# A change to a kernel

A Trainium2 kernel in raw Bass. Each change is traced through the code before it is run; then its result is given, and at the end why.

## The reference

~~~python
import numpy as np
import jax
import jax.numpy as jnp
def _softmax(x, axis=-1):
    return jax.nn.softmax(x, axis=axis)
def _gelu(x):
    return jax.nn.gelu(x, approximate=True)
def _silu(x):
    return jax.nn.silu(x)
def _sigmoid(x):
    return jax.nn.sigmoid(x)
def _layernorm(x, axis=-1, eps=1e-05):
    m = jnp.mean(x, axis=axis, keepdims=True)
    v = jnp.var(x, axis=axis, keepdims=True)
    return (x - m) / jnp.sqrt(v + eps)
def _scatter_add(tgt, idx, src, axis=0):
    return tgt.at[idx].add(src)
def _segment_sum(src, seg, n):
    return jax.ops.segment_sum(src, seg, n)
kernel_name = 'mk_macaron_d1_jaxref_r8_b718cc'
def setup_inputs(seed: int=0):
    np.random.seed(seed)
    _w = jnp.asarray
    def _L0_attn_setup():
        import jax, jax.numpy as jnp
        import numpy as np
        import math
        D_MODEL = 128
        N_HEADS = 16
        D_HEAD = D_MODEL // N_HEADS
        MAX_SEQ_LEN = 256
        BASE = 10000.0
        def _rope_tables(L):
            pos = jnp.arange(L, dtype=jnp.float32)[:, None]
            freqs = jnp.exp(-math.log(BASE) * jnp.arange(0, D_HEAD, 2, dtype=jnp.float32) / D_HEAD)
            angles = pos * freqs
            return (jnp.sin(angles), jnp.cos(angles))
        def _apply_rope(x, sin, cos):
            s = sin[None, :, None, :]
            c = cos[None, :, None, :]
            x_even, x_odd = (x[..., ::2], x[..., 1::2])
            rot_even = x_even * c - x_odd * s
            rot_odd = x_even * s + x_odd * c
            return jnp.stack([rot_even, rot_odd], axis=-1).reshape(x.shape)
        key = jax.random.key(seed)
        k0, k1, k2, k3, k4 = jax.random.split(key, 5)
        B, L = (2, 256)
        scale = 1.0 / math.sqrt(D_MODEL)
        return {'x': jax.random.normal(k0, (B, L, D_MODEL), dtype=jnp.float32), 'W_q': jax.random.normal(k1, (D_MODEL, D_MODEL), dtype=jnp.float32) * scale, 'W_k': jax.random.normal(k2, (D_MODEL, D_MODEL), dtype=jnp.float32) * scale, 'W_v': jax.random.normal(k3, (D_MODEL, D_MODEL), dtype=jnp.float32) * scale, 'W_o': jax.random.normal(k4, (D_MODEL, D_MODEL), dtype=jnp.float32) * scale}
    _L0_attn_in = _L0_attn_setup()
    def _L0_ffn_setup():
        import jax, jax.numpy as jnp
        import numpy as np
        B, S, H, F, E = (1, 256, 128, 256, 8)
        def _swiglu(x, wg, wu, wd):
            return jax.nn.silu(x @ wg.T) * (x @ wu.T) @ wd.T
        key = jax.random.key(seed)
        ks = jax.random.split(key, 8)
        sc = 1.0 / np.sqrt(H)
        scf = 1.0 / np.sqrt(F)
        return {'hidden_states': jax.random.normal(ks[0], (B, S, H), jnp.float32), 'gate_w': jax.random.normal(ks[1], (E, H), jnp.float32) * sc, 'shared_gate': jax.random.normal(ks[2], (F, H), jnp.float32) * sc, 'shared_up': jax.random.normal(ks[3], (F, H), jnp.float32) * sc, 'shared_down': jax.random.normal(ks[4], (H, F), jnp.float32) * scf, 'r_gate': jax.random.normal(ks[5], (E, F, H), jnp.float32) * sc, 'r_up': jax.random.normal(ks[6], (E, F, H), jnp.float32) * sc, 'r_down': jax.random.normal(ks[7], (E, H, F), jnp.float32) * scf}
    _L0_ffn_in = _L0_ffn_setup()
    _d = {'L0_attn_x': _L0_attn_in['x'], 'L0_attn_W_q': _L0_attn_in['W_q'], 'L0_attn_W_k': _L0_attn_in['W_k'], 'L0_attn_W_v': _L0_attn_in['W_v'], 'L0_attn_W_o': _L0_attn_in['W_o'], 'L0_ffn_gate_w': _L0_ffn_in['gate_w'], 'L0_ffn_shared_gate': _L0_ffn_in['shared_gate'], 'L0_ffn_shared_up': _L0_ffn_in['shared_up'], 'L0_ffn_shared_down': _L0_ffn_in['shared_down'], 'L0_ffn_r_gate': _L0_ffn_in['r_gate'], 'L0_ffn_r_up': _L0_ffn_in['r_up'], 'L0_ffn_r_down': _L0_ffn_in['r_down']}
    _x0 = _d['L0_attn_x']
    _d['L0_attn_x'] = jax.random.normal(jax.random.fold_in(jax.random.key(seed), 1), (8, 256, 128), dtype=_x0.dtype)
    del _x0
    return _d
def reference(L0_attn_x, L0_attn_W_q, L0_attn_W_k, L0_attn_W_v, L0_attn_W_o, L0_ffn_gate_w, L0_ffn_shared_gate, L0_ffn_shared_up, L0_ffn_shared_down, L0_ffn_r_gate, L0_ffn_r_up, L0_ffn_r_down):
    def _L0_attn_ref(x, W_q, W_k, W_v, W_o):
        import jax, jax.numpy as jnp
        import numpy as np
        import math
        D_MODEL = 128
        N_HEADS = 16
        D_HEAD = D_MODEL // N_HEADS
        MAX_SEQ_LEN = 256
        BASE = 10000.0
        def _rope_tables(L):
            pos = jnp.arange(L, dtype=jnp.float32)[:, None]
            freqs = jnp.exp(-math.log(BASE) * jnp.arange(0, D_HEAD, 2, dtype=jnp.float32) / D_HEAD)
            angles = pos * freqs
            return (jnp.sin(angles), jnp.cos(angles))
        def _apply_rope(x, sin, cos):
            s = sin[None, :, None, :]
            c = cos[None, :, None, :]
            x_even, x_odd = (x[..., ::2], x[..., 1::2])
            rot_even = x_even * c - x_odd * s
            rot_odd = x_even * s + x_odd * c
            return jnp.stack([rot_even, rot_odd], axis=-1).reshape(x.shape)
        B, L, _ = x.shape
        sin, cos = _rope_tables(L)
        q = (x @ W_q.T).reshape(B, L, N_HEADS, D_HEAD)
        k = (x @ W_k.T).reshape(B, L, N_HEADS, D_HEAD)
        v = (x @ W_v.T).reshape(B, L, N_HEADS, D_HEAD)
        q = _apply_rope(q, sin, cos)
        k = _apply_rope(k, sin, cos)
        scores = jnp.einsum('blhd,bshd->bhls', q, k) / math.sqrt(D_HEAD)
        weights = jax.nn.softmax(scores, axis=-1)
        out = jnp.einsum('bhls,bshd->blhd', weights, v).reshape(B, L, D_MODEL)
        return out @ W_o.T
    def _L0_ffn_ref(hidden_states, gate_w, shared_gate, shared_up, shared_down, r_gate, r_up, r_down):
        import jax, jax.numpy as jnp
        import numpy as np
        B, S, H, F, E = (1, 256, 128, 256, 8)
        def _swiglu(x, wg, wu, wd):
            return jax.nn.silu(x @ wg.T) * (x @ wu.T) @ wd.T
        b, s, h = hidden_states.shape
        x = hidden_states.reshape(-1, h)
        shared_out = _swiglu(x, shared_gate, shared_up, shared_down)
        logits = x @ gate_w.T
        top_id = jnp.argmax(logits, axis=-1)
        score = jax.nn.sigmoid(jnp.max(logits, axis=-1))
        xs = x * score[:, None]
        def body(acc, ws):
            wg, wu, wd, e = ws
            xe = jnp.where((top_id == e)[:, None], xs, 0.0)
            return (acc + _swiglu(xe, wg, wu, wd), None)
        acc0 = jnp.zeros_like(x)
        routed_out, _ = jax.lax.scan(body, acc0, (r_gate, r_up, r_down, jnp.arange(E)))
        return (shared_out + routed_out).reshape(b, s, h)
    x = L0_attn_x
    x = x + 0.5 * _L0_ffn_ref(_layernorm(x, axis=-1), L0_ffn_gate_w, L0_ffn_shared_gate, L0_ffn_shared_up, L0_ffn_shared_down, L0_ffn_r_gate, L0_ffn_r_up, L0_ffn_r_down)
    x = x + _L0_attn_ref(_layernorm(x, axis=-1), L0_attn_W_q, L0_attn_W_k, L0_attn_W_v, L0_attn_W_o)
    x = x + 0.5 * _L0_ffn_ref(_layernorm(x, axis=-1), L0_ffn_gate_w, L0_ffn_shared_gate, L0_ffn_shared_up, L0_ffn_shared_down, L0_ffn_r_gate, L0_ffn_r_up, L0_ffn_r_down)
    return x
_drawn_inputs = setup_inputs
def setup_inputs(seed=0):
    import zlib
    import numpy as np
    out = dict(_drawn_inputs(seed))
    spreads = {}
    factors = {}
    for name, (base, spread) in spreads.items():
        noise = np.random.default_rng([zlib.crc32(name.encode()), seed]).standard_normal(out[name].shape)
        drawn = base * np.exp(spread * noise) if base else spread * noise
        out[name] = jnp.asarray(drawn.astype(out[name].dtype))
    for name, factor in factors.items():
        out[name] = (out[name] * factor).astype(out[name].dtype)
    return out
~~~

## The kernel

This version passes the check below. Parts that the changes do not touch are left out, as marked.

~~~python
from contextlib import ExitStack
import concourse.bass as bass
from concourse import mybir
from concourse.alu_op_type import AluOpType as ALU
import numpy as np
ACT = mybir.ActivationFunctionType
AX = mybir.AxisListType
F32 = mybir.dt.float32
BF16 = mybir.dt.bfloat16
I32 = mybir.dt.int32
U32 = mybir.dt.uint32
P = 128
D = 128
B, L = 8, 256
H, DH = 16, 8
F = 256
E = 8
N = B * L
TILES = N // P
CHUNK = 4
CHUNKS = TILES // CHUNK
# ... lines 22 to 35 left out
QUADS = H // 4
def build(nc, x_in, wqkv_in, wo_in, wgate_in, shgu_in, shdn_in, rgu_in, rdn_in, tab_in, tabb_in, out):
    ctx = ExitStack()
    with ctx:
        def sb(name, shape, dt):
            return ctx.enter_context(nc.sbuf_tensor(name, shape, dt))
        def sem(name):
            return ctx.enter_context(nc.semaphore(name))
# ... lines 44 to 47 left out
        wo = sb("wo", [D, D], F32)
        wgate = sb("wgate", [D, E], F32)
        shgu = sb("shgu", [D, 2 * F], F32)
# ... lines 51 to 54 left out
        tabb = sb("tabb", [P, TABB_COLS], BF16)
# ... lines 56 to 69 left out
        identb = tabb[:, 0:P]
        upper = tabb[:, P:2 * P]
        onesb = tabb[:, 2 * P:3 * P]
# ... lines 73 to 123 left out
        parts = [sb(f"parts{u}", [P, 2, 2, 2, H // 2, KROWS], BF16) for u in range(2)]
        qkT = [sb(f"qkT{u}", [P, 2, 2, H // 4, L], BF16) for u in range(2)]
        vstage = sb("vstage", [P, 2, 2, D], F32)
        vx = [sb(f"vx{u}", [P, 2, H, 32], F32) for u in range(2)]
        negmax = sb("negmax", [P, 2, 2, H], F32)
        mrem = sb("mrem", [P, 2, H // 2], F32)
# ... lines 130 to 133 left out
        oT = sb("oT", [D, L], F32)
        bank = [ctx.enter_context(nc.psum_tensor(f"bank{i}", [P, 512], F32)) for i in range(8)]
        work, sbank, stbank, pvbank = bank[0:2], bank[2:4], bank[4:7], bank[7]
        gate_bank, up_bank, down_bank, rank_bank = bank[4:6], bank[6:8], bank[1], bank[2]
        gT_bank, gu_bank, hT_bank, ry_bank = bank[4:6], bank[6:8], bank[3], bank[2]
        logits_bank = ((bank[3], bank[7]), (bank[3], bank[0]))
# ... lines 140 to 143 left out
        def turned_bank(n, c):
            return bank[2 * n + c % 2]
        x_loaded = sems("x_loaded", CHUNKS)
# ... lines 147 to 150 left out
        xT_filled, xT_copied = sem("xT_filled"), sem("xT_copied")
# ... lines 152 to 163 left out
        uses = ["qkv0", "qkv1", "mb", "back", "oT", "wo", "ma", "xT"]
        lag = dict(qkv0=2, qkv1=2, back=-1, mb=0, oT=-1, wo=-1, ma=1, xT=3)
        filled = {n: sem("filled_" + n) for n in uses}
        emptied = {n: sem("emptied_" + n) for n in uses}
# ... lines 168 to 171 left out
        st_filled, exp_done, pv_done, pv_copied = sem("st_filled"), sem("exp_done"), sem("pv_done"), sem("pv_copied")
# ... lines 173 to 183 left out
        HH = H // 2
# ... lines 185 to 189 left out
        class Turn:
            def __init__(self, i):
                self.i, self.u, self.v = i, i % 2, 1 - i % 2
                has = lambda k: 0 <= i + k < B
                self.e, self.m, self.pr, self.nx, self.nx2, self.f = (has(k) for k in (0, 1, 2, 3, 4, -1))
            def unit(self, n):
                k = n + H - HH + AHEAD
                b, half, k = (self.i + k // H, k % H // HH, k % HH)
                return (b, half, k) if 0 <= b < B else None
            def early(self, late):
                c = self.i - late - (B - CHUNKS)
                return c if 0 <= c < CHUNKS - 1 else None
        def work_of(name):
            return work[uses.index(name) % 2]
        def st_bank(i, h):
            return (H * i + h) % 3
        def attention(turn):
            for i in range(-2, B + 1):
# ... lines 208 to 213 left out
        def _(sp):
            def turn_rows(b, half, t):
                u, s = b % 2, slice(t * P, (t + 1) * P)
                sp.wait_ge(part3, 2 * b + t + 1)
                if b >= 2:
                    sp.wait_ge(st_filled, H * (b - 2) + HH * (half + 1))
# ... lines 220 to 230 left out
            sp.dma_start(tabb[:], tabb_in).then_inc(tab_loaded, 16)
            sp.dma_start(wgate[:], wgate_in).then_inc(gate_loaded, 16)
            for c in range(1, CHUNKS):
                sp.dma_start(x[:, c * CHUNK:(c + 1) * CHUNK, :], xv[c]).then_inc(x_loaded[c], 16)
            sp.dma_start(shgu[:], shgu_in).then_inc(shw_loaded, 16)
# ... lines 236 to 241 left out
            sp.dma_start(wo[:], wo_in).then_inc(aw_loaded, 16)
            for n in range(2):
# ... lines 244 to 262 left out
                if n == 0:
                    attention_rows(range(1, B))
# ... lines 265 to 270 left out
        def _(pool):
# ... lines 272 to 276 left out
            def ffn_rstd(n, c):
                pool.wait_ge(ln_stats, n * CHUNKS + c + 1)
# ... lines 279 to 302 left out
            for c in range(CHUNKS):
# ... lines 304 to 308 left out
            for u in range(2):
                v5 = vx[u][:].rearrange("p t (f s g) c -> p (t f) s g c", f=2, s=2)
                for s_ in range(2):
                    g.memset(v5[:, :, s_, :, 16 + s_:17 + s_], 1.0).then_inc(consts_set, 1)
                for t in range(2):
                    g.memset(part_at(u, t, 1, slice(MCOL, MCOL + 3)), 1.0).then_inc(consts_set, 1)
            def turn(T, piece=None):
                i, u, v = T.i, T.u, T.v
                def split_max(b, half):
                    w, h0 = b % 2, half * HH
                    pool.wait_ge(s_reduced, H * b + HH * half + HH)
                    m = negmax[:, w, :, h0:h0 + HH]
                    mc = [parts[w][:, :, half, 0, :, MCOL + k] for k in range(3)]
                    st.link(g.tensor_copy(mc[0], m))
                    st.link(g.tensor_tensor(mrem[:], m, mc[0], ALU.subtract))
                    st.link(g.tensor_copy(mc[1], mrem[:]))
                    g.tensor_tensor(mc[2], mrem[:], mc[1], ALU.subtract).then_inc(m_split, 1)
                def clear_max_parts():
                    pool.wait_ge(filled["mb"], i + 1)
                    for t in range(2):
                        g.memset(part_at(u, t, 0, slice(MCOL, MCOL + 3)), 0.0)
                def rotate(t):
                    pool.wait_ge(roped, 2 * (i + 2) + t + 1)
                    g.tensor_tensor(rot[:, t, :], rc[:, t, :], rs[:, t, :], ALU.add).then_inc(rotated, 1)
                def remainder(t):
                    pool.wait_ge(part1, 2 * (i + 2) + t + 1)
                    for q in range(2):
                        cols = slice(q * D, (q + 1) * D)
                        ins = g.tensor_tensor(by_half(rem[:, t, cols]), by_half(rot[:, t, cols]), part_at(u, t, q, slice(2 * DH, 3 * DH)), ALU.subtract)
                    ins.then_inc(rem_ready, 1)
                def third(t):
                    pool.wait_ge(part2, 2 * (i + 2) + t + 1)
                    for q, at in ((0, 3), (1, 0)):
                        ins = g.tensor_tensor(
                            part_at(u, t, q, slice(at * DH, (at + 1) * DH)), by_half(rem[:, t, q * D:(q + 1) * D]),
                            part_at(u, t, q, slice(5 * DH, 6 * DH)), ALU.subtract)
                    ins.then_inc(part3, 1)
                def values(t):
                    vs = vstage[:, v, t, :].rearrange("p (f s g d) -> p f s g d", f=2, s=2, g=4)
                    vd = vx[v][:, t].rearrange("p (f s g) c -> p f s g c", f=2, s=2)
                    for k in range(2):
                        ins = g.tensor_copy(vd[:, :, k, :, k * DH:(k + 1) * DH], vs[:, :, k])
                    if t == 1:
                        ins.then_inc(vx_ready, 1)
                def inverse_std():
                    pool.wait_ge(a_stats, i + 4)
                    st.link(g.tensor_scalar_add(rstd2[:, v, :], meanvar2[:, v, :, 1], EPS))
                    g.tensor_tensor(rstd2[:, v, :], rstd2[:, v, :], neghalf[:, 0:2], ALU.pow).then_inc(a_rstd, 1)
                def normalise_rows(t):
                    pool.wait_ge(a_rstd, i + 4)
                    g.tensor_scalar(xn2[:, v, t, :], x[:, 2 * (i + 3) + t, :], meanvar2[:, v, t, 0:1], rstd2[:, v, t:t + 1],
                                    ALU.subtract, ALU.mult).then_inc(a_xn, 1)
# ... lines 361 to 367 stand in the diff
                    inverse_std()
                    return
                if i == -2:
                    return
                if i == -1:
                    rotate(0)
                    rotate(1)
                    remainder(0)
                    remainder(1)
                    third(0)
                    third(1)
                    spread_values()
                    split_max(0, 0)
                    inverse_std()
                    normalise_rows(0)
                    normalise_rows(1)
                    return
                if T.e:
                    split_max(i, 1)
                if T.pr:
                    rotate(0)
                    rotate(1)
                    clear_max_parts()
                if T.nx:
                    inverse_std()
                if T.pr:
                    remainder(0)
                if T.nx:
                    normalise_rows(0)
                if T.pr:
                    remainder(1)
                if T.nx:
                    normalise_rows(1)
                if T.pr:
                    third(0)
                if T.m:
                    split_max(i + 1, 0)
                if T.pr:
                    third(1)
                if T.m:
                    spread_values()
                if T.early(0) is not None:
                    ffn_rstd(1, T.early(0))
            def beside_routed(j):
                if j == 13:
                    turn(Turn(-3), "deviation")
                if j == 15:
                    turn(Turn(-2), "deviation")
            scatter_results(0)
            attention(turn)
            scatter(1, 0, range(BEFORE_RSTD))
            ffn_rstd(1, CHUNKS - 1)
# ... lines 420 to 423 left out
        def _(act):
            a = nc.scalar
            def copy_chunk(n, c):
                act.wait_ge(xT_filled, n * CHUNKS + c + 1)
                a.copy(xnT[:, c * 512:(c + 1) * 512], turned_bank(n, c)[:]).then_inc(xT_copied, 1)
# ... lines 429 to 435 left out
            def silu(n, c):
                act.wait_ge(sg_filled, n * CHUNKS + c + 1)
                if n * CHUNKS + c:
                    act.wait_ge(sh_ready, n * CHUNKS + c)
                for k in range(2):
                    ins = a.activation(sgate[:, k, :], gate_bank[k][:], ACT.Silu)
                    ins.then_inc(ssilu, 1)
            def ffn(n):
                if n == 0:
                    copy_chunk(n, 0)
                    copy_chunk(n, 1)
                    tanh(n, 0)
                    copy_chunk(n, 2)
                    copy_chunk(n, 3)
                    scale(n, 0, range(FIRST[0]))
                    tanh(n, 1)
                    silu(n, 0)
                    scale(n, 1, range(FIRST[0], 10))
                    silu(n, 1)
                    scale(n, 1, range(10, TILES))
                    silu(n, 2)
                else:
                    scale(n, 0, range(HELD, FIRST[1]))
                    silu(n, 1)
                    copy_chunk(n, CHUNKS - 1)
                    tanh(n, 1)
                    silu(n, 2)
                    scale(n, 1, range(FIRST[1], TILES))
                silu(n, 3)
                r = n * SLOT_TILES
                def copy_gT(j):
                    act.wait_ge(gT_filled, r + j + 1)
                    a.copy(xgT[:, j % 2, :], gT_bank[j % 2][:, 0:P]).then_inc(gT_copied, 1)
                def turn(j, u, has):
                    if has(1):
                        act.wait_ge(gu_filled, r + j + 2)
                        if r + j + 1 >= 2:
                            act.wait_ge(rh_ready, r + j)
                        a.activation(rsg[:, 1 - u, :], gu_bank[1 - u][:, 0:F], ACT.Silu).then_inc(rsilu, 1)
                    if has(3):
                        copy_gT(j + 3)
                    if has(0):
                        act.wait_ge(hT_filled, r + j + 1)
                        if r + j >= 2:
                            act.wait_ge(ry_filled, r + j - 1)
                        a.copy(rhT[:, u, :, :].rearrange("p k s -> p (k s)"), hT_bank[:, 0:2 * P]).then_inc(hT_copied, 1)
                    if n == 0 and j >= 21 and j < 23:
                        attention_turn(Turn(-2), j - 21)
                copy_gT(0)
                copy_gT(1)
                routed(turn)
            def attention_turn(T, piece=None):
                i, u, v = T.i, T.u, T.v
# ... lines 489 to 495 stand in the diff
                    act.wait_ge(filled[name], seq + 1)
                    a.copy(qkT[w][:, half, 0].rearrange("p r s -> p (r s)"), work_of(name)[:].bitcast(BF16)).then_inc(emptied[name], 1)
                def part(t, rows, src, into, ready, done):
                    act.wait_ge(ready, 2 * (i + 2) + t + 1)
                    if ready is rotated and i >= 0:
                        act.wait_ge(filled["mb"], i + 1)
                    for q in range(2):
                        part_of = by_half(src[:, t, q * D:(q + 1) * D])
                        dst = part_at(u, t, q, slice(0, MCOL)).rearrange("p f h (s d) -> p f h s d", s=6)[:, :, :, into[q], :]
                        ins = a.copy(dst, part_of.unsqueeze(3).to_broadcast([P, 2, HH, rows, DH]))
                    ins.then_inc(done, 1)
                def copy_turned():
                    act.wait_ge(filled["xT"], i + 4)
                    a.copy(xnT2[:, v, :], work_of("xT")[:, 0:L]).then_inc(emptied["xT"], 1)
                first = lambda t: part(t, 3, rot, (slice(0, 6, 2), slice(1, 4)), rotated, part1)
                second = lambda t: part(t, 2, rem, (slice(1, 6, 4), slice(4, 6)), rem_ready, part2)
                if piece is not None:
                    first(piece)
                    return
                if i == -2:
                    second(0)
                    second(1)
                    copy_turned()
                    return
                for n in range(H):
                    if T.e:
                        exponentials(n)
# ... lines 523 to 529 stand in the diff
                    if n == 4 and T.pr:
                        first(0)
                    if n == 6 and T.pr:
                        first(1)
                    if n == 7 and T.pr:
                        second(0)
                    if n == (8 if i == -1 else 9) and T.pr:
                        second(1)
                    if n == 8 and T.f:
                        act.wait_ge(filled["oT"], i)
# ... lines 540 to 546 stand in the diff
                    if i == B and n == 0:
                        a.activation(table_use[:, 2:3], neghalf[:, 0:1], ACT.Silu)
                        scale(1, 0, range(HELD))
            act.wait_ge(consts_set, 2)
            a.activation(table_use[:, 0:1], neghalf[:, 0:1], ACT.Silu)
            for u in range(2):
                a.copy(parts[u][:].bitcast(F32).rearrange("p t f q h c -> p (t f q h c)"), zero[:].to_broadcast([P, 2048])).then_inc(buffers_cleared, 1)
            ffn(0)
            attention(attention_turn)
            ffn(1)
        @block.vector
        def _(dve):
            v_ = nc.vector
            st = Steps(dve, dve_step)
            def normalise(o_, x_, mv, r_):
                return v_.tensor_scalar(o_, x_, mv, r_, ALU.subtract, ALU.mult)
            def moments(n, c):
                if n == 0:
                    dve.wait_ge(x_loaded[c], 16)
                else:
                    dve.wait_ge(emptied["wo"], 2 * c + 2)
                for i in range(c * CHUNK, (c + 1) * CHUNK):
                    ins = v_.bn_stats(stats[:, i, :], x[:, i, :])
                st.link(ins)
                for i in range(c * CHUNK, (c + 1) * CHUNK):
                    ins = v_.bn_aggr(meanvar[:, i, :], stats[:, i, :])
                ins.then_inc(ln_stats, 1)
            def normalise_chunk(n, c):
                dve.wait_ge(ln_rstd, n * CHUNKS + c + 1)
                for i in range(c * CHUNK, (c + 1) * CHUNK):
                    ins = normalise(xn[:, i, :], x[:, i, :], meanvar[:, i, 0:1], rstd[:, i:i + 1])
                    ins.then_inc(xn_ready, 1)
            def copy_chunk(n, c):
                dve.wait_ge(xT_filled, n * CHUNKS + c + 1)
                v_.tensor_copy(xnT[:, c * 512:(c + 1) * 512], turned_bank(n, c)[:]).then_inc(xT_copied, 1)
            def choose(n, b):
                s = STEP[n][b]
                w = s.stop - s.start
                dve.wait_ge(lg_filled, 2 * n + b + 1)
                lg = logits_of(n, b).rearrange("p (i e) -> p i e", e=E)
                lg_all = lambda a_: a_[:, s].unsqueeze(2).to_broadcast([P, w, E])
                v_.tensor_reduce(top[:, s], lg, AX.X, ALU.max).then_inc(top_ready, 1)
                dve.wait_ge(top_ready, 2 * n + b + 1)
                st.link(v_.tensor_tensor(is_top[:, s, :], lg, lg_all(top), ALU.is_equal))
                em8 = eminus8.unsqueeze(1).to_broadcast([P, w, E])
                st.link(v_.tensor_tensor(is_top[:, s, :], is_top[:, s, :], em8, ALU.mult))
                st.link(v_.tensor_reduce(first_top[:, s], is_top[:, s, :], AX.X, ALU.min))
                st.link(v_.tensor_tensor(onehot[:, s, :], em8, lg_all(first_top), ALU.is_equal))
                v_.tensor_copy(onehotb[:, s, :], onehot[:, s, :]).then_inc(onehot_ready, 1)
            def weigh(n, b):
                s = STEP[n][b]
                dve.wait_ge(tanh_ready, 2 * n + b + 1)
                v_.tensor_scalar(score[:, s], tanh_half[:, s], 0.5, 0.5, ALU.mult, ALU.add).then_inc(score_ready, 1)
# ... lines 600 to 638 left out
            def shared_hidden(n, c):
                k0 = n * CHUNKS + c
# ... lines 641 to 647 left out
            def ffn(n):
                def shared_add(c):
                    dve.wait_ge(sy_filled, n * CHUNKS + c + 1)
# ... lines 651 to 670 left out
                else:
                    moments(n, CHUNKS - 1)
                    normalise_chunk(n, CHUNKS - 1)
# ... lines 674 to 678 left out
                for c in range(2, CHUNKS):
# ... lines 680 to 683 left out
                shared_add(CHUNKS - 1)
# ... lines 685 to 700 left out
            def add_experts(n, k):
                i0, i1 = PIECES[k]
                if i0 == 0:
                    dve.wait_ge(sy_added, CHUNKS * (n + 1))
# ... lines 705 to 707 left out
            def turn(T, piece=None):
                i, u, v = T.i, T.u, T.v
                def copy_queries(name):
                    w, seq, half = (u, i, 1) if name == "mb" else (v, i + 1, 0)
                    dve.wait_ge(filled[name], seq + 1)
                    v_.tensor_copy(qkT[w][:, half, 0].rearrange("p r s -> p (r s)"), work_of(name)[:].bitcast(BF16)).then_inc(emptied[name], 1)
                def maxima(b, half, k):
                    w, h0 = b % 2, half * HH
                    dve.wait_ge(s_filled, H * b + HH * half + k + 1)
                    v_.tensor_reduce(negmax[:, w, :, h0 + k], sbank[(h0 + k) % 2][:].rearrange("p (t s) -> p t s", t=2),
                                     AX.X, ALU.max, negate=True).then_inc(s_reduced, 1)
                def rope(t):
# ... lines 720 to 728 left out
                    v_.tensor_tensor(heads(rc[:, t, :]), heads(qk), cos[:, t, :].unsqueeze(1).to_broadcast([P, 2 * H, DH]), ALU.mult)
                    for odd in range(2):
                        ins = v_.tensor_tensor(pairs(rs[:, t, :])[:, :, :, odd], pairs(qk)[:, :, :, 1 - odd],
                                               sn[:, :, odd].unsqueeze(1).to_broadcast([P, 2 * H, DH // 2]), ALU.mult)
# ... lines 733 to 735 left out
                    v_.tensor_copy(vstage[:, u, t, :], bk[:, 2 * D:3 * D]).then_inc(emptied[name], 1)
# ... lines 737 to 746 left out
                def divide():
# ... lines 748 to 756 left out
                    ins.then_inc(emptied["back"], 1)
# ... lines 758 to 762 left out
                def add_attention():
                    dve.wait_ge(filled["wo"], i)
                    v_.tensor_tensor(tile(2 * (i - 1), 2), work_of("wo")[:, 0:L], tile(2 * (i - 1), 2), ALU.add).then_inc(emptied["wo"], 1)
                def copy_turned():
                    dve.wait_ge(filled["xT"], i + 4)
                    v_.tensor_copy(xnT2[:, v, :], work_of("xT")[:, 0:L]).then_inc(emptied["xT"], 1)
# ... lines 769 to 815 left out
                for n in range(H):
# ... lines 817 to 822 left out
                    if n == (4 if i == B - 1 else 10) and T.early(1) is not None:
                        normalise_chunk(1, T.early(1))
                    if i == B - 1 and n == 4:
                        copy_chunk(1, 0)
                        copy_chunk(1, 1)
                    if i == B - 1 and n == 6:
                        copy_chunk(1, 2)
                    if i == B - 1 and n == 9:
                        choose(1, 0)
                    if i == B - 1 and n == 13:
# ... lines 833 to 843 left out
                    if n == (4 if i == B else 7) and T.f:
                        divide()
                    if i == B and n == 5:
# ... lines 847 to 884 left out
        def _(pe):
            t_ = nc.tensor
            def mm(o_, l, r, start=True, stop=True, **k):
                return t_.matmul(o_, l, r, start=start, stop=stop, **k)
            def turn_chunk(n, c):
                pe.wait_ge(xn_ready, (n * CHUNKS + c + 1) * CHUNK)
                if c >= 2:
                    pe.wait_ge(xT_copied, n * CHUNKS + c - 1)
# ... lines 893 to 895 left out
            def logits(n, c):
                if n == 0 and c == 0:
                    pe.wait_ge(gate_loaded, 16)
                pe.wait_ge(xT_copied, n * CHUNKS + c + 1 + (n == 1 and c == 0))
                b = int(c * CHUNK >= FIRST[n])
                for i in range(c * CHUNK, (c + 1) * CHUNK):
                    at = (i - STEP[n][b].start) * E
                    ins = mm(logits_of(n, b)[:, at:at + E], xnT[:, i * P:(i + 1) * P], wgate[:])
                if (c + 1) * CHUNK == STEP[n][b].stop:
                    ins.then_inc(lg_filled, 1)
            def count(n, b):
# ... lines 907 to 911 left out
                mm(rank[:, s.start * E:s.stop * E], upper, oh[:, s, :].rearrange("p i e -> p (i e)"), start=(b == 0), stop=False, skip_group_check=True)
                for i in range(s.start, s.stop):
                    w = TILES - i
                    ins = mm(rank[:, (i + 1) * E:].rearrange("p (i e) -> p i e", e=E), onesb,
                             oh[:, i:i + 1, :].to_broadcast([P, w, E]), start=False, stop=(i == s.stop - 1), skip_group_check=True)
                ins.then_inc(rank_filled, 1)
            def shared_gate(n, c, halves=range(2)):
                k0 = n * CHUNKS + c
                if k0:
                    pe.wait_ge(ssilu, 2 * k0)
                for k in halves:
                    ins = mm(gate_bank[k][:], shgu[:, k * P:(k + 1) * P], xnT[:, c * 512:(c + 1) * 512])
                if k:
                    ins.then_inc(sg_filled, 1)
            def shared_up(n, c):
                k0 = n * CHUNKS + c
                if k0:
                    pe.wait_ge(sh_ready, k0)
                for k in range(2):
                    mm(up_bank[k][:], shgu[:, F + k * P:F + (k + 1) * P], xnT[:, c * 512:(c + 1) * 512]).then_inc(su_filled, 1)
            def shared_down(n, c):
                k0 = n * CHUNKS + c
# ... lines 934 to 936 left out
                for i in range(CHUNK):
                    for k in range(2):
                        ins = mm(down_bank[:, i * P:(i + 1) * P], sh[:, c % 2, k, i * P:(i + 1) * P], shdn[:, k, :],
                                 start=(k == 0), stop=(k == 1))
                ins.then_inc(sy_filled, 1)
            def ffn(n):
# ... lines 943 to 962 left out
                else:
                    shared_gate(n, 1)
                    shared_up(n, 1)
                    pe.wait_ge(emptied["wo"], B)
                    shared_down(n, 0)
                    turn_chunk(n, CHUNKS - 1)
                    logits(n, CHUNKS - 1)
# ... lines 970 to 991 left out
                def turn(j, u, has):
                    if has(1):
# ... lines 994 to 996 left out
                        mm(gu_bank[1 - u][:], xgT[:, 1 - u, :], rgu[:, bass.ds(experts[j + 1] * (2 * F), 2 * F)]).then_inc(gu_filled, 1)
# ... lines 998 to 1006 left out
                    if has(-1):
                        v = 1 - u
                        pe.wait_ge(hT_copied, r + j)
                        if r + j >= 2:
                            pe.wait_ge(ys_ready, r + j - 1)
                        for k in range(2):
                            ins = mm(ry_bank[:, 0:D], rhT[:, v, k, :], rdn[:, bass.ds(experts[j - 1] * (2 * D) + k * D, D)], start=(k == 0), stop=(k == 1))
                        ins.then_inc(ry_filled, 1)
                    if n == 0 and j == 18:
                        pe.wait_ge(sy_added, CHUNKS)
                        attention_turn(Turn(-3), "rows")
                    if n == 0 and j == 19:
                        pe.wait_ge(aw_loaded, 32)
                        attention_turn(Turn(-2), "project")
                turn_g(0)
                turn_g(1)
                routed(turn)
            def attention_turn(T, piece=None):
                i, u, v = T.i, T.u, T.v
                def work_bank(name):
                    at = uses.index(name)
                    for back in range(2, 3 * len(uses), 2):
                        before_ = uses[(at - back) % len(uses)]
                        seq = i - (back - at + len(uses) - 1) // len(uses) + lag[before_]
                        if 0 <= seq < B:
                            pe.wait_ge(emptied[before_], seq + 1)
                            break
                    return work_of(name)
                def turn_parts(name):
                    w, half = (u, 1) if name == "mb" else (v, 0)
                    to = work_bank(name)[:].bitcast(BF16)
                    for pair in range(4):
                        for t in range(2):
                            at = (2 * pair + t) * P
                            ins = t_.transpose(to[:, at:at + P], parts[w][:, t, half, 0, 2 * pair:2 * pair + 2, :].rearrange("p a c -> p (a c)"), identb)
                    ins.then_inc(filled[name], 1)
                def scores(b, half, k):
                    at = H * b + HH * half + k
                    if k == 0:
                        pe.wait_ge(qk_turned[half][b % 2], 32 * (b // 2 + 1))
                    if at >= 2:
                        pe.wait_ge(s_reduced, at - 1)
                def score_part(b, half, k, t):
                    rows, at = slice(k % 2 * KROWS, (k % 2 + 1) * KROWS), H * b + HH * half + k
                    ins = mm(sbank[at % 2][:, t * L:(t + 1) * L], qkT[b % 2][rows, half, 0, k // 2, t * P:(t + 1) * P], qkT[b % 2][rows, half, 1, k // 2, :])
                    if t:
                        ins.then_inc(s_filled, 1)
                def scores_t(h):
                    if h % HH == 0:
                        pe.wait_ge(emptied[("ma", "mb")[h // HH]], i + 1)
                    if H * i + h >= 3:
                        pe.wait_ge(exp_done, H * i + h - 2)
                def score_t_part(h, k):
                    rows, half, r = slice(h % 2 * KROWS, (h % 2 + 1) * KROWS), h // HH, h % HH // 2
# ... lines 1061 to 1079 stand in the diff
                        pe.wait_ge(emptied["xT"], i + 3)
                    mm(w[:, 0:3 * D], xnT2[:, u, t * P:(t + 1) * P], wqkv[:]).then_inc(filled[f"qkv{t}"], 1)
                def turn_back():
                    w = work_bank("back")
                    pe.wait_ge(pv_copied, i)
                    for c in range(4):
                        ins = t_.transpose(w[:, c * P:(c + 1) * P], pvs[:, c % 2, (c // 2) * P:(c // 2 + 1) * P], ident)
                    ins.then_inc(filled["back"], 1)
                def turn_out():
                    w = work_bank("oT")
                    pe.wait_ge(emptied["back"], i)
                    for t in range(2):
                        ins = t_.transpose(w[:, t * P:(t + 1) * P], oatt[:, t, :], ident)
                    ins.then_inc(filled["oT"], 1)
                def project_out():
                    w = work_bank("wo")
                    pe.wait_ge(emptied["oT"], i)
                    for t in range(2):
                        ins = mm(w[:, t * P:(t + 1) * P], oT[:, t * P:(t + 1) * P], wo[:])
                    ins.then_inc(filled["wo"], 1)
                def turn_normalised():
                    w = work_bank("xT")
                    pe.wait_ge(a_xn, 2 * (i + 3) + 2)
                    for t in range(2):
                        ins = t_.transpose(w[:, t * P:(t + 1) * P], xn2[:, v, t, :], ident)
                    ins.then_inc(filled["xT"], 1)
                if piece == "rows":
                    turn_normalised()
                    return
                if piece == "project":
                    project(0)
                    project(1)
                    return
                if i == -2:
                    turn_normalised()
                    return
                if i == -1:
                    project(0)
                    project(1)
                for n in range(H):
                    unit = T.unit(n)
                    if unit:
                        scores(*unit)
                        score_part(*unit, 0)
                    if T.e:
                        scores_t(n)
                        score_t_part(n, 0)
                    if unit:
                        score_part(*unit, 1)
                    if T.e:
                        score_t_part(n, 1)
                    if i == B - 1 and n == 4:
                        for c in range(2):
                            pe.wait_ge(s_reduced, H * B)
                            turn_chunk(1, c)
                    if i == B - 1 and n == 6:
                        turn_chunk(1, 2)
                    if i == B - 1 and n in (7, 8, 9):
                        logits(1, n - 7)
                    if i == B - 1 and n == 13:
                        count(1, 0)
                    if i == B and n == 4:
                        pe.wait_ge(exp_done, H * B)
                        shared_gate(1, 0)
# ... lines 1144 to 1160 stand in the diff
                        turn_out()
                    if n == 11 and T.f:
                        project_out()
# ... lines 1164 to 1170 stand in the diff
            for s_ in (gT_copied, rh_ready, hT_copied, ys_ready):
                pe.wait_ge(s_, SLOT_TILES)
            attention(attention_turn)
            ffn(1)
TAB_COLS = P + 4 * DH + 4 * E + 2 * E * E + E + SLOT_TILES + TILES + SLOT_TILES
TABB_COLS = 3 * P
def tables():
    f = np.float32
    freqs = np.exp((-np.log(10000.0)).astype(f) * np.arange(0, DH, 2, dtype=f) / f(DH)).astype(f)
    angle = (np.arange(L, dtype=f)[:, None] * freqs).astype(f)
    by_tile = lambda a: a.reshape(2, P, DH).transpose(1, 0, 2).reshape(P, 2 * DH)
    cos = by_tile(np.repeat(np.cos(angle), 2, axis=1))
    sin = by_tile(np.stack([-np.sin(angle), np.sin(angle)], axis=-1))
    row = lambda a: np.tile(np.asarray(a, f).reshape(1, -1), (P, 1))
    ones = np.ones((E, E))
    tab = np.concatenate([np.eye(P, dtype=f), cos, sin, row([np.arange(1, 17) * P, np.arange(16) * P + 1]),
                          row(P * np.concatenate([np.triu(ones, 1), np.tril(ones, -1)], axis=1)), row(np.arange(E) - E),
                          row(np.arange(SLOT_TILES) * P), np.arange(N, dtype=f).reshape(P, TILES), N + np.arange(SLOT_TILES * P, dtype=f).reshape(-1, P).T], axis=1)
    tabb = np.concatenate([np.eye(P), np.triu(np.ones((P, P)), 1), np.ones((P, P))], axis=1)
    return np.ascontiguousarray(tab, f), tabb
def kernel(L0_attn_x, L0_attn_W_q, L0_attn_W_k, L0_attn_W_v, L0_attn_W_o, L0_ffn_gate_w, L0_ffn_shared_gate,
           L0_ffn_shared_up, L0_ffn_shared_down, L0_ffn_r_gate, L0_ffn_r_up, L0_ffn_r_down):
    import ml_dtypes
    import concourse.bacc as bacc
    from concourse.bass_utils import run_bass_kernel_spmd as run
    tab, tabb = tables()
    cols = lambda *a: np.concatenate([np.transpose(w) for w in a], axis=1)
    two = np.concatenate([np.transpose(L0_ffn_r_gate, (2, 0, 1)), np.transpose(L0_ffn_r_up, (2, 0, 1))], axis=2)
    arrays = {
        "x": np.reshape(np.transpose(np.reshape(L0_attn_x, (TILES, P, D)), (1, 0, 2)), (P, TILES * D)),
        "wqkv": cols(L0_attn_W_q, L0_attn_W_k, L0_attn_W_v),
        "wo": np.transpose(L0_attn_W_o),
        "wgate": np.transpose(L0_ffn_gate_w),
        "shgu": cols(L0_ffn_shared_gate, L0_ffn_shared_up),
        "shdn": np.transpose(np.reshape(np.transpose(L0_ffn_shared_down), (2, P, D)), (1, 0, 2)),
        "rgu": np.reshape(two, (D, E * 2 * F)),
        "rdn": np.reshape(np.transpose(np.reshape(L0_ffn_r_down, (E, D, 2, P)), (3, 0, 2, 1)), (P, E * 2 * D)),
        "tab": tab,
        "tabb": tabb.astype(ml_dtypes.bfloat16),
    }
    arrays = {k: np.ascontiguousarray(v) for k, v in arrays.items()}
    nc = bacc.Bacc("TRN2", target_bir_lowering=False, num_devices=1)
    aps = [nc.dram_tensor("in_" + k, v.shape, mybir.dt.from_np(v.dtype), kind="ExternalInput").ap() for k, v in arrays.items()]
    out = nc.dram_tensor("out_x", (P, TILES * D), F32, kind="ExternalOutput").ap()
    build(nc, *aps, out)
    r = run(nc, [{"in_" + k: v for k, v in arrays.items()}], core_ids=[0])
    return np.reshape(np.transpose(np.reshape(r.results[0]["out_x"], (P, TILES, D)), (1, 0, 2)), (B, L, D))
~~~

## The check

Each version is built for the chip and then run in the instruction-level simulator with its race detector on. The run must end, and the outputs must be finite and agree with the reference within bounds. A version can fail by a data race, a semaphore race, a deadlock, NaN or inf, wrong values, a read of memory that it has not written, or a refusal by the build. The simulator fills memory that was never written with NaN and refuses most reads of bytes that still belong to an earlier tile.

## Change 1, to the kernel above

~~~diff
--- before.py
+++ after.py
@@ -361,7 +361,7 @@
                 def spread_values():
                     pool.wait_ge(emptied["qkv1"], i + 2)
                     if i >= 1:
-                        pool.wait_ge(pv_done, 8 * i)
+                        pool.wait_ge(pv_done, 4 * i)
                     values(0)
                     values(1)
                 if piece == "deviation":
@@ -489,7 +489,7 @@
                 def exponentials(h):
                     act.wait_ge(st_filled, 16 * i + h + 1)
                     if i >= 1 or h >= 8:
-                        act.wait_ge(pv_done, 8 * i + h // 2 - 3)
+                        act.wait_ge(pv_done, 4 * i + (h // 4 - 1))
                     a.activation(probs[:, h % 8, :], stbank[st_bank(i, h)][:], ACT.Exp, scale=float(DH) ** -0.5).then_inc(exp_done, 1)
                 def copy_queries(name):
                     w, seq, half = (u, i, 1) if name == "mb" else (v, i + 1, 0)
@@ -523,7 +523,7 @@
                     if i == -1 and n == 10:
                         a.activation(table_use[:, 1:2], neghalf[:, 0:1], ACT.Exp)
                     if n == 2 and T.f:
-                        act.wait_ge(pv_done, 8 * i)
+                        act.wait_ge(pv_done, 4 * i)
                         a.copy(pvs[:].rearrange("p f s -> p (f s)"), pvbank[:]).then_inc(pv_copied, 1)
                     if i == B and n == 4:
                         silu(1, 0)
@@ -540,7 +540,7 @@
                         a.copy(oT[:], work_of("oT")[:, 0:L]).then_inc(emptied["oT"], 1)
                     if n == 12 and T.m:
                         copy_queries("ma")
-                    if n == 13 and T.nx and i >= 0:
+                    if n == 14 and T.nx and i >= 0:
                         copy_turned()
                     if i == B - 1 and n == 11:
                         tanh(1, 0)
@@ -1061,19 +1061,30 @@
                     ins = mm(stbank[st_bank(i, h)][:, k * L:(k + 1) * L], qkT[u][rows, half, 1, r, k * P:(k + 1) * P], qkT[u][rows, half, 0, r, :])
                     if k:
                         ins.then_inc(st_filled, 1)
-                def values(b, m):
-                    if m == 0:
+                def values(b, k):
+                    if k == 0:
                         pe.wait_ge(vx_ready, b + 1)
                         if b >= 1:
                             pe.wait_ge(pv_copied, b)
-                    pe.wait_ge(exp_done, H * b + 2 * m + 2)
-                    f_, s2 = m // 4, m // 2 % 2
+                    pe.wait_ge(exp_done, H * b + 4 * k + 4)
+                    f_, s2 = k // 2, k % 2
                     for c in range(2):
-                        for h in (2 * m, 2 * m + 1):
-                            g = h % 4
+                        for g in range(4):
+                            h = 4 * k + g
                             ins = mm(pvbank[32 * g:32 * g + 32, f_ * L:(f_ + 1) * L], vx[b % 2][:, c, h, :],
                                      probs[:, h % 8, c * L:(c + 1) * L], start=(s2 == 0 and c == 0), stop=(s2 == 1 and c == 1))
                     ins.then_inc(pv_done, 1)
+                def unread(n):
+                    if n < 7:
+                        to = work[1]
+                        pe.wait_ge(emptied["wo"], i - 1)
+                    elif n < 10:
+                        to = bank[2]
+                        pe.wait_ge(xT_copied, CHUNKS + 3)
+                    else:
+                        to = work[0]
+                        pe.wait_ge(emptied["oT"], i)
+                    mm(to[:, 0:TABB_COLS], onesb, tabb[:])
                 def project(t):
                     w = work_bank(f"qkv{t}")
                     if t == 0:
@@ -1144,17 +1155,17 @@
                     if i == B and n == 6:
                         pe.wait_ge(pv_copied, B)
                         shared_up(1, 0)
-                    if n in (0, 2) and T.f:
-                        values(i - 1, 6 + n // 2)
+                    if n == 2 and T.f:
+                        values(i - 1, 3)
                     if n in (1, 3) and T.pr and i >= 0:
                         project(n // 2)
                     if n == 5 and T.e:
                         pe.wait_ge(m_split, 2 * i + 2)
                         turn_parts("mb")
-                    if n == 6 and T.e:
-                        values(i, 0)
-                    if n in (6, 8, 10, 12, 14) and T.e:
-                        values(i, n // 2 - 2)
+                    if n in (6, 10, 14) and T.e:
+                        values(i, n // 4 - 1)
+                    if i == B - 1 and n >= 3 and n != 7:
+                        unread(n)
                     if n == (4 if i == B else 7) and T.f:
                         turn_back()
                     if n == 9 and T.f:
@@ -1164,7 +1175,7 @@
                     if n == 13 and T.m:
                         pe.wait_ge(m_split, 2 * (i + 1) + 1)
                         turn_parts("ma")
-                    if n == (15 if i == -1 else 14) and T.nx:
+                    if n == 15 and T.nx:
                         turn_normalised()
             expert_regs = [pe.alloc_register(f"expert{k}") for k in range(SLOT_TILES)]
             ffn(0)
~~~

### Trace

1. The hunks, in order.
   - Pool `spread_values`: the `pv_done` threshold goes from 8*i to 4*i. It guards `vx`.
   - ACT `exponentials`: the threshold becomes `4 * i + (h // 4 - 1)`. It guards `probs`, slot h%8.
   - ACT copy of `pvbank` to `pvs`: threshold 4*i.
   - ACT `copy_turned` for i>=0 moves from n=13 to n=14.
   - PE `values(b, k)` takes four heads per step, with four steps per batch. A new `unread(n)` multiplies `onesb` by `tabb` into bank 1, bank 2 or bank 0.
   - PE call sites: `values(i-1, 3)` at n=2, `values(i, 0..2)` at n=6, 10, 14, and `unread` in turn 7 for n=3..6 and 8..15.
   - PE `turn_normalised` is at n=15 in every turn that has it.

2. Is every head still multiplied once, into the right place? Before, h was 2m or 2m+1, with f=m//4, s2=m//2%2, g=h%4. Now h=4k+g, f_=k//2, s2=k%2. Head 5 was m=2, f=0, s2=1, g=1; now k=1 gives the same. Head 14 was m=7, f=1, s2=1, g=2; now k=3 gives the same. Both cover 0..15.

3. Do the accumulation groups in `pvbank` still hold? Output partitions 32g..32g+31 are one quadrant. Per quadrant the order is s2=0 c=0 (start), c=1, then s2=1 c=0, c=1 (stop), and only then f_=1 starts. The Trainium skill's PSUM page says a starting matmul clears bits over one bank in the quadrants it writes, and keeps the data. Four groups are open, each in its own quadrant; the start for f_=1 clears bits only after f_=0 has stopped in that quadrant. The sums survive.

4. `probs` slot reuse. Head 8 of turn i needs `pv_done` 4i+1, which is `values(i,0)`, reader of heads 0..3. Head 12 needs 4i+2, reader of heads 4..7. Heads 0..3 of turn i need 4i-1, meaning k=2 of turn i-1, reader of heads 8..11 in slots 0..3. Heads 4..7 need 4i, meaning k=3. In turn 0, heads 0..7 skip the wait on fresh slots. The increment is on the last matmul of a step, and matmuls complete in program order. Each overwrite waits for its reader.

5. Other thresholds. `spread_values` in turn i writes `vx[v]`, last read in batch i-1; 4i is exactly all four steps of batches 0..i-1. The copy to `pvs` at 4i likewise follows `values(i-1,3)`, and `turn_back` of turn i-1 came earlier on PE, so its read of `pvs` is over. `values(i,0)` waits `pv_copied` i before overwriting `pvbank`.

6. Could the coarser steps lock PE and ACT? In turn i, n=2: `values(i-1,3)` needs `exp_done` 16i, and `scores_t(2)` needs the same 16i just before. Those exponentials need at most 4(i-1)+2, done at n=10 of the previous turn. ACT heads 0..2 need 4i-1, issued at n=14 of the previous turn; then its copy needs 4i, from n=2. PE n=6 needs `exp_done` 16i+4 and the copy. `scores_t(7)` needs head 4, whose threshold 4i came at n=2. PE n=10 needs heads 0..7; n=14 needs heads 0..11, threshold 4i+1 from n=6. `scores_t(15)` needs head 12, threshold 4i+2 from n=10. Turn 8 still runs n=2, so step 32 is issued, and ACT's wait there is for 32. No cycle closes.

7. `xT`. ACT at n=14 has finished issuing head 14 and waits `filled["xT"]` i+4. PE gives it at n=15 after `scores_t(15)`, which needs `exp_done` 16i+13, heads 0..12. So ACT may stand at n=14. The next reader, `project(0)` at n=1 of turn i+1, waits `emptied["xT"]` (i+1)+3. The bank's next user, `qkv1`, finds xT as the preceding use with the same count. For turn -1, n=15 was already the value. The remaining condition at PE n=15 is the score unit's `s_reduced`, which depends on DVE; DVE's schedule is partly left out, but the printed parts there do not need ACT's n=15.

8. `unread` operands: bf16 [128,128] stationary, bf16 [128,384] moving, fp32 [128,384] output, 1536 bytes in one 2048-byte bank. `tabb` comes from one DMA, and `count(0, ·)` and the earlier transposes already read it on PE.

9. `unread`, n=3..6, bank 1, waiting `emptied["wo"]` 6. In turn 6 `add_attention` reads bank 1 for batch 5 and raises the count to 6. In turn 6 and early turn 7 no qkv1 (i+2 is out) and no xT (i+3 is out) is made. So that reader was the last. `turn_back` at n=7 writes the bank later on the same queue, so none of these `unread` writes overwrites the transposed result. DVE's add for turn 6 needs PE's n=11 of turn 6, already issued.

10. `unread`, n=8 and 9, bank 2, waiting `xT_copied` 7. Four counts come from the first FFN, and DVE then copies chunks 0, 1, 2 of the second, in order; chunk 3 is copied only in ACT's `ffn(1)`. So 7 means chunk 2 has left bank 2. The score reductions were finished at n=4 by `s_reduced` H*B. Would the wait at n=8 hang? DVE copies chunk 2 at its n=6, ahead of its n=7 `divide`; PE filled it at n=6. `logits(1,0)` to `logits(1,2)` use bank 3. `count(1,0)` at n=13 starts bank 2 afresh with start true, after both dummy writes. No group is damaged.

11. `unread`, n=10..15, bank 0, waiting `emptied["oT"]` 7. `turn_out` is issued at n=9, and ACT copies it at its n=8 before head 9. PE through n=9 needs only head 6, so ACT can arrive. `turn_out` itself had waited for mb count 8. No ma or qkv0 follows in turn 7, and `logits(1,3)` in bank 0 comes in `ffn(1)`. `project_out` writes bank 1. No concurrent reader of bank 0 appears.

12. Any further `pv_done` wait in a left-out line cannot be checked; every printed one is rescaled. The riskiest new access is the dummy write to bank 2 at n=8, closed by `pe.wait_ge(xT_copied, CHUNKS + 3)`. Nothing traced breaks order, values or progress, so the version should pass.

Verdict before the run: it passes the check (chance of passing: 88 in 100).

### Result

The version passed the check. It also gave the right result on a Trainium2 chip.

## Why change 1 passed

A near version produced NaN or inf:

~~~text
NonfiniteError: shgu has 132 nan elements, 0.201416015625%
~~~

From that version to this one:

~~~diff
--- before.py
+++ after.py
@@ -1085,5 +1085,5 @@
                         to = work[0]
                         pe.wait_ge(emptied["oT"], i)
-                    mm(to[:], onesb, shgu[:].bitcast(BF16)[:, 0:512])
+                    mm(to[:, 0:TABB_COLS], onesb, tabb[:])
                 def project(t):
                     w = work_bank(f"qkv{t}")
~~~

The added `unread(n)` is the place that could most easily have broken. It runs extra matmuls whose results nothing uses, so their operands need only be written, finite and legal, and their target banks free.

The passing line is `mm(to[:, 0:TABB_COLS], onesb, tabb[:])`. `tabb` is a bf16 table built by `tables()` from an identity, a triangle of ones and a block of ones. It is loaded by `sp.dma_start(tabb[:], tabb_in)`, so every element is 0 or 1.

The near version streamed `shgu[:].bitcast(BF16)[:, 0:512]`. `shgu` is F32; read as BF16, each word becomes two numbers, and the half made of low mantissa bits can carry an all-ones exponent with a nonzero fraction, which is NaN. The message says so: `shgu has 132 nan elements, 0.201416015625%`, which is 132 of 65536, exactly 128 × 512. The fp32 weights themselves are finite. The rule comes from the message: the check refuses a non-finite operand of a matmul like this one, even where the product is discarded.

The targets are kept free by `pe.wait_ge(emptied["wo"], i - 1)`, `pe.wait_ge(xT_copied, CHUNKS + 3)` and `pe.wait_ge(emptied["oT"], i)`. The rescaled `pv_done` waits, 4 per batch, match four `values` steps.

The trace in hindsight. The forecast was right. Steps 8 to 11 carry the new matmuls, and steps 2 to 6 the regrouped `values`. Step 8 checks dtype, shape, bank size and that `tabb` is written; it does not ask whether its values are finite, which is what the near version failed on, though `tables()` settles it.

Two sentences of the trace claim too much, without harm to the verdict. Step 1 puts `turn_normalised` at n=15 in every turn that has it, but the `"rows"` piece and turn -2 call it outside the loop. Step 7 calls `s_reduced` the remaining condition at PE n=15, but `turn_normalised` also waits there for `a_xn` and, through `work_bank`, for the bank's last reader.

Step 7 rests partly on left-out DVE lines, as it says, and step 12 names possible unseen `pv_done` waits. Step 10's order of the DVE chunk-2 copy and `divide` leans on printed lines with gaps between them. The pass settles for the simulated run that no deadlock or race arises there, and the chip run gave the right result.

To carry over. When a change adds a matmul whose result is discarded, check its operands' values under the dtype they are read as, along with the target bank's last reader: an F32 tensor bitcast to BF16 can hold NaN and fail this check.
